# A change to a kernel

A Trainium2 kernel in raw Bass. Each change is traced through the code before it is run; then its result is given, and at the end why.

## The kernel

This version passes the check below. Parts that the changes do not touch are left out, as marked.

~~~python
from collections import namedtuple
from contextlib import ExitStack, contextmanager
import numpy as np
import concourse.bass as bass
from concourse import mybir
from concourse.alu_op_type import AluOpType as ALU
F32 = mybir.dt.float32
F16 = mybir.dt.float16
BF16 = mybir.dt.bfloat16
U32 = mybir.dt.uint32
I32 = mybir.dt.int32
ACT = mybir.ActivationFunctionType
X = mybir.AxisListType.X
P = 128
B, T, C, CC, TC = 16, 256, 128, 64, 64
TILES = B * T // P
H = 16
HID = 512
K4 = HID // P
# ... lines 20 to 26 left out
ROW = 2 * C + 1 + E
class Prog:
    def __init__(self, nc, ctx, io):
        self.nc, self.ctx, self.io = nc, ctx, io
        self.turn, self.old = 0, []
    def sb(self, name, shape, dt=F32, ctx=None):
        return (ctx or self.ctx).enter_context(self.nc.sbuf_tensor(name, shape, dt))
    def sem(self, name):
        return self.nc.alloc_semaphore(name)
# ... lines 36 to 42 left out
        before = self.nc.snapshot_sems()
# ... lines 44 to 58 left out
    for _ in range(products):
# ... lines 60 to 63 left out
    pr.ident = pr.sb("ident", [P, P])
    pr.ident16 = pr.sb("ident16", [P, P], F16)
    pr.identb = pr.sb("identb", [P, P], BF16)
    pr.hide_later = pr.sb("hide_later", [P, 4, P], BF16)
    pr.pow_half = pr.sb("pow_half", [P, 8])
    pr.pow_one = pr.sb("pow_one", [P, 8])
    pr.ones = pr.sb("ones", [P, P])
# ... lines 71 to 84 left out
    pr.first = pr.sb("first", [P, 8])
# ... lines 86 to 90 left out
class LayerNorm:
    def __init__(self, pr, name, tiles, mem, twice=False, add=False, old=None):
        self.nc, self.tiles, self.twice, self.add = pr.nc, tiles, twice, add
        if old:
            self.stat, self.mv, self.tmp, self.rstd = old.stat, old.mv, old.tmp, old.rstd
        else:
            self.stat = pr.sb(name + "_stat", [P, tiles, 6], F32, mem)
            self.mv = pr.sb(name + "_mv", [P, tiles, 2], F32, mem)
            self.tmp = pr.sb(name + "_tmp", [P, 3, tiles], F32, mem)
            self.rstd = pr.sb(name + "_rstd", [P, tiles], F32, mem)
        self.pow_half, self.pow_one = pr.pow_half, pr.pow_one
        self.stats_done, self.aggr_done = pr.sem(name + "_stats"), pr.sem(name + "_aggr")
        self.var_ready, self.rstd_ready = pr.sem(name + "_var"), pr.sem(name + "_rstd")
        if twice:
            self.pow_done = pr.sem(name + "_pow")
    def vector_stats(self, n, src, rows=P):
        v, tiles = self.nc.vector, self.tiles
# ... lines 108 to 119 left out
    def gpsimd_rstd(self, n, rows=P):
        g = self.nc.gpsimd
        mv, tmp, r = self.mv[0:rows], self.tmp[0:rows], self.rstd[0:rows, :]
        half, minus = self.pow_half[0:rows, 0:self.tiles], self.pow_one[0:rows, 0:self.tiles]
        if self.add:
            g.wait_ge(self.aggr_done, n + 1)
            g.tensor_scalar(tmp[:, 0, :], mv[:, :, 1], EPS, None, ALU.add).then_inc(self.var_ready, 1)
        g.wait_ge(self.var_ready, n + 1)
        if not self.twice:
            g.tensor_tensor(r, tmp[:, 0, :], half, ALU.pow).then_inc(self.rstd_ready, 1)
            return
        g.tensor_tensor(tmp[:, 1, :], tmp[:, 0, :], minus, ALU.pow)
        g.tensor_tensor(r, tmp[:, 0, :], half, ALU.pow).then_inc(self.pow_done, 1)
        g.wait_ge(self.pow_done, 4 * n + 1)
        g.tensor_tensor(tmp[:, 2, :], mv[:, :, 1], tmp[:, 1, :], ALU.mult).then_inc(self.pow_done, 1)
        g.wait_ge(self.pow_done, 4 * n + 2)
        g.tensor_scalar(tmp[:, 2, :], tmp[:, 2, :], EPS, None, ALU.add).then_inc(self.pow_done, 1)
        g.wait_ge(self.pow_done, 4 * n + 3)
        g.tensor_tensor(tmp[:, 1, :], tmp[:, 2, :], half, ALU.pow).then_inc(self.pow_done, 1)
        g.wait_ge(self.pow_done, 4 * n + 4)
        g.tensor_tensor(r, r, tmp[:, 1, :], ALU.mult).then_inc(self.rstd_ready, 1)
# ... lines 141 to 147 left out
class Weights:
    def __init__(self, pr, mem, tag):
        self.pr, self.mem, self.tag, self.tiles, self.loads = pr, mem, tag, {}, []
        self.sem = pr.sem(tag + "_w")
# ... lines 152 to 164 left out
class Ring:
    def __init__(self, size):
        self.size, self.uses, self.place, self.drain = size, [], {}, {}
        self.drained = {"a": 0, "v": 0}
# ... lines 169 to 175 left out
    def full(self, use):
        return self.place[use] + 1
# ... lines 178 to 180 left out
def l0_attention(pr, mem, ffn, meanwhile):
    nc, io, psum = pr.nc, pr.io, pr.psum
    D, G, W = 8, 4, 32
# ... lines 184 to 186 left out
    U, M, NV = 10, 8, 5
# ... lines 188 to 195 left out
    res = pr.sb("a_res", [P, 2, C], F32, mem)
# ... lines 197 to 226 left out
    nm = pr.sb("a_nm", [P, 2, 4, 2, G], F16, mem)
# ... lines 228 to 238 left out
    pro_full, pro_a, pro_v = (pr.sem("a_pro_" + x) for x in ("full", "a", "v"))
# ... lines 240 to 243 left out
    SLOT = {"z": -28, "q0": -20, "q1": -16, "v": -14, "k": -15, "qk0": -24, "kc": -13, "ck": -23, "cv": -13,
            "qk1": -22, "nm": -3, "e0": 12, "e1": 13, "e2": 13, "e3": 18, "e4": 20}
    MAXIMA = {m: m - (12 if m < 5 else 11) for m in range(M)}
    FIRST, LAST = -4, B + 1
    def batches(n, u, slots):
        pairs = [(part, *divmod(U * n + u - slot, U)) for part, slot in slots.items()]
# ... lines 250 to 254 left out
    ring = Ring(2)
# ... lines 256 to 278 left out
        bank = bank_of(use)
# ... lines 280 to 354 left out
    def tensor_scores(n, u):
# ... lines 356 to 360 left out
        first = score_bank(n, u)
# ... lines 362 to 389 left out
    def tensor_max(n, m):
# ... lines 391 to 400 left out
        first = max_bank(n, m)
# ... lines 402 to 457 left out
        for m, batch in first_maxima(n, u):
# ... lines 459 to 465 left out
        for m, batch in last_maxima(n, u):
# ... lines 467 to 521 left out
        bank = bank_of(use)
# ... lines 523 to 574 left out
        for m, batch in first_maxima(n, u):
# ... lines 576 to 579 left out
        for m, batch in last_maxima(n, u):
            vector_max(batch, m)
        for k, batch in batches(n, u, {0: -38, 1: -29}):
# ... lines 583 to 588 left out
        bank = bank_of(use)
# ... lines 590 to 617 left out
    def scalar_scores(n, u):
# ... lines 619 to 623 left out
        first = score_bank(n, u)
# ... lines 625 to 635 left out
        for use, batch in batches(n, u, {0: 9, 1: 11, 2: 12}):
            scalar_values(batch, use)
        for t, batch in batches(n, u, {0: -22, 1: -21}):
# ... lines 639 to 675 left out
        for _, batch in batches(n, u, {0: -34}):
            ln.gpsimd_rstd(batch)
        for _, batch in batches(n, u, {0: -30}):
            gpsimd_context(batch)
        for t, batch in batches(n, u, {0: -21, 1: -18, 2: -17}):
# ... lines 681 to 690 left out
    tail, last = U * B + 3, U * (B + 1)
# ... lines 692 to 699 left out
class FirstFfn:
    def __init__(self, pr, mem):
        self.nc, self.io, self.x = pr.nc, pr.io, pr.x
        w = self.w = Weights(pr, mem, "f")
        for name in ("w1_s", "w2_s", "h1_s", "h2_s"):
            w.add(name, [P, K4], (None, pr.io["L0_ffn_" + name]))
        w.add("w3_s", [P, C], (None, pr.io["L0_ffn_w3_s"].partition_broadcast(P)))
        self.start = w.start
        self.shapes = {"w1_w": [P, HID], "w2_w": [P, HID], "h1_w": [P, K4, HID], "h2_w": [P, K4, HID], "w3_w": [P, K4, C]}
        self.parts = {x: [pr.sb(f"f_{x}{half}", shape, F16, mem) for half in "hl"] for x, shape in self.shapes.items()}
        self.z = [pr.sb(f"f_z{i}", [P, 4, C], F32, mem) for i in range(2)]
        self.ln = LayerNorm(pr, "f_ln", 4, mem)
        self.high, self.low, self.z_ready, self.pro_full = (
            pr.sem("f_" + x) for x in ("high", "low", "z", "pro_full"))
        self.pieces = [("w1_w", None), ("w2_w", None), *(("h1_w", k) for k in range(K4)),
                       *(("h2_w", k) for k in range(K4)), ("w3_w", None)]
    def stage(self, mem):
        self.w.mem = mem
        for name, shape in self.shapes.items():
            self.w.add(name, shape, (None, self.io["L0_ffn_" + name]))
    def free_tiles(self):
        return [m[:, :, :].bitcast(F32) for x in ("h1_w", "h2_w") for m in self.parts[x]]
# ... lines 722 to 729 left out
    def vector_normed(self, n, k):
        tokens = self.x[:, 4 * n:4 * n + 4, :]
# ... lines 732 to 737 left out
def l0_ffn(pr, mem, early, before, after, meanwhile):
    nc, psum = pr.nc, pr.psum
    w, parts, z, ln, z_ready, pro_full = early.w, early.parts, early.z, early.ln, early.z_ready, early.pro_full
# ... lines 741 to 745 left out
    gate, whole, zT, res = spare[0:2], spare[2:4], [], pr.xo[:, 24:28, :]
# ... lines 747 to 753 left out
    full, act_done, gated, low_done = (pr.sem("f_" + x) for x in ("full", "act", "gated", "lows"))
    y_full, y_out, added = (pr.sem("f_" + x) for x in ("y_full", "y_out", "added"))
    NB = TILES // 4
    SLOTS = 16
    LAST = SLOTS - 2
# ... lines 759 to 761 left out
    after.tokens_done, after.sums_free, after.done = added, y_out, LAST
# ... lines 763 to 772 left out
        ring = (0, 1, 4) if n == NB - 1 else (0, 1, 2, 3)
        return psum[:, ring[u % len(ring)], :]
    def tensor_product(n, u):
        p, bank = n % 2, bank_of(n, u)
# ... lines 777 to 805 left out
        bank = psum[:, 4, :]
# ... lines 807 to 816 left out
        bank = psum[:, 6, :]
# ... lines 818 to 848 left out
        bank = bank_of(n, 2 * m + 1)
# ... lines 850 to 864 left out
    def vector_closing(n):
        tokens = pr.x[:, 4 * n:4 * n + 4, :]
# ... lines 867 to 911 left out
        m, bank, out = u % 4, bank_of(n, u), outputs(u, n)
# ... lines 913 to 970 left out
def mha_ffn(pr, mem, tag, w, dst, tiles, old, before, meanwhile, after=None, routing=None):
# ... lines 972 to 977 left out
    res = pr.sb(tag + "_res", [P, 4, C], F32, mem)
    ln = LayerNorm(pr, tag + "_ln", 4, mem, old=old)
    z_ready, pro_full, zT_ready = (pr.sem(f"{tag}_{x}") for x in ("z", "pro_full", "zT"))
    full, act_done, y_full, y_out, added = (pr.sem(f"{tag}_{x}") for x in ("full", "act", "y_full", "y_out", "added"))
    if routing:
        added, routing.before = routing.added, before
    NB, SLOTS = TILES // 4, 4
    LAST = NB + 2 if routing else NB
# ... lines 986 to 988 left out
        after.tokens_done, after.banks_free, after.banks_free_at, after.done = added, act_done, 4 * NB, -2
# ... lines 990 to 1031 left out
        bank, to = psum[:, 4, :], slice(t * P, t * P + P)
# ... lines 1033 to 1045 left out
    def vector_closing(n):
        tokens = dst[:, 4 * n:4 * n + 4, :]
# ... lines 1048 to 1058 left out
    def vector_normed(n, k):
        tokens = src[:, 4 * n:4 * n + 4, :]
# ... lines 1061 to 1111 left out
    def scalar_program():
        for n in range(-1, LAST + 1):
            for slot in range(SLOTS):
                if 0 <= n < NB:
                    scalar_hidden(n, slot)
                if 0 <= n + 1 < NB and slot == PRO:
                    nc.scalar.wait_ge(pro_full, n + 2)
                    if n >= 1:
                        nc.scalar.wait_ge(full, 4 * n)
# ... lines 1121 to 1156 left out
    def sync_program():
        for n in range(NB):
            routing.sync_store(n)
        for p in range(3):
            nc.sync.wait_ge(routing.there[p], 64 * len(range(p, NB, 3)))
# ... lines 1162 to 1168 left out
class SelfAttention:
    U, G, D = 8, 4, 32
    SLOT = {"z": -18, "q0": -16, "k0": -16, "q1": -14, "k1": -14, "v0": -12, "v1": -12, "o": 22, "nm": -2}
# ... lines 1172 to 1175 left out
    FIRST_MAX, FIRST, LAST = -9, -28, 8 * (B - 1) + 16
# ... lines 1177 to 1180 left out
    OUTS = 1
    SCALE = float(D) ** -0.5
    def __init__(self, pr, mem, tag, w):
        self.pr, self.nc, self.w, self.tag = pr, pr.nc, w, tag
        G, H2 = self.G, range(3)
        sb = lambda name, shape, dt=F32: pr.sb(f"{tag}_{name}", shape, dt, mem)
        self.z = [sb(f"z{i}", [P, 2, C]) for i in range(2)]
        self.zi = sb("zi", [P, 2, C])
        self.zT = [sb("zTx", [P, T]), sb("zTy", [P, T])]
        self.zTh = [sb("zTxh", [P, T], F16), sb("zTyh", [P, T], F16)]
        self.zTl = [sb("zTxl", [P, T], F16), sb("zTyl", [P, T], F16)]
        self.halves = {x: [sb(f"{x}{half}", [P, HID], F16) for half in "hl"] for x in ("wq", "wk", "wv")}
        self.QT = [[sb(f"QT{half}{i}", [P, G, T], F16) for half in "hl"] for i in H2]
        self.KT = [[sb(f"KT{half}{i}", [P, G, T], F16) for half in "hl"] for i in H2]
        self.V = [sb(f"V{i}", [P, 2, HID]) for i in H2]
        self.nm = sb("nm", [P, 2, P], F16)
        self.group_row = sb("group_row", [P, G, P], F16)
        self.group_col = sb("group_col", [P, G, self.D])
        self.group = sb("group", [P, G])
        self.ln_in = LayerNorm(pr, tag + "_lni", 2, mem, twice=True)
        self.ln_x = LayerNorm(pr, tag + "_lnx", 2, mem)
        sem = lambda name: pr.sem(f"{tag}_{name}")
        self.split_high, self.split_low, self.z_there = sem("split_high"), sem("split_low"), sem("z_there")
        self.u_done, self.u_ready, self.z_ready, self.z_low = sem("u_done"), sem("u_ready"), sem("z"), sem("z_low")
        self.pro_full, self.pro_a, self.pro_v, self.high = sem("pro_full"), sem("pro_a"), sem("pro_v"), sem("high")
        self.max_full, self.max_done = sem("max_full"), sem("max")
        self.st_full, self.exp_done, self.sel_done = sem("st_full"), sem("exp"), sem("sel")
        self.sums_done, self.av_done, self.num_out = sem("sums_done"), sem("av"), sem("num")
        self.sums_out = sem("sums_out")
        self.rden_done, self.rb_there, self.oT_ready = sem("rden"), sem("rb"), sem("oT")
        self.biased, self.xo_done, self.x_done = sem("biased"), sem("xo_done"), sem("x_done")
        self.prepared = sem("prepared")
        self.ring, self.highs = Ring(2), {}
        for s in range(self.FIRST, self.LAST + 1):
            for use in self.parts(s, self.SLOT):
                self.ring.add(use, "v" if use[0][0] in "qk" else "a")
                if use[0][0] in "qk":
                    self.highs[use] = len(self.highs) + 1
# ... lines 1219 to 1221 left out
        sb = lambda name, shape, dt=F32: self.pr.sb(f"{self.tag}_{name}", shape, dt, mem)
# ... lines 1223 to 1225 left out
        self.res = sb("res", [P, 2, C])
    def parts(self, s, slots):
        pairs = [(part, *divmod(s - slot, self.U)) for part, slot in slots.items()]
        early = [(part, n) for part in slots if part in self.EARLY for n in (B - 2, B - 1) if s == self.U * n + self.EARLY[part]]
        if "o" in slots and s == self.U * (B - 3) + self.SOONER:
            early.append(("o", B - 3))
        return [(part, batch) for part, batch, rest in pairs
                if rest == 0 and 0 <= batch < B and (batch < B - 2 or part not in self.EARLY)
                and (part, batch) != ("o", B - 3)] + early
# ... lines 1235 to 1238 left out
    def tokens(self, m, n):
        return m[:, 2 * n:2 * n + 2, :]
    def row2(self, name):
        return self.w[name][:, :].unsqueeze(1).to_broadcast([P, 2, C])
    def vector_prepare(self):
        v, G, done = self.nc.vector, self.G, self.prepared
# ... lines 1245 to 1252 left out
    def gpsimd_split(self, i):
# ... lines 1254 to 1259 left out
        g.tensor_tensor(low[:, :], self.w[x][:, :], high[:, :], ALU.subtract).then_inc(self.split_low, 1)
# ... lines 1261 to 1266 left out
    def tensor_projection(self, use):
        t, (part, n) = self.nc.tensor, use
        kind, bank = part[0], self.bank_of(use)
        if self.ring.before(use):
            self.tensor_drained(self.ring.before(use))
        if part == "z":
# ... lines 1273 to 1275 left out
            inst.then_inc(self.pro_full, 1)
        elif kind in "qk":
# ... lines 1278 to 1290 left out
            inst.then_inc(self.pro_full, 1)
        elif kind == "v":
# ... lines 1293 to 1295 left out
            t.matmul(bank, self.zTl[1][:, rows], wh[:, :], start=False, stop=True).then_inc(self.pro_full, 1)
        elif part == "nm":
# ... lines 1298 to 1300 left out
            inst.then_inc(self.pro_full, 1)
        else:
            t.wait_ge(self.oT_ready, n + 1)
# ... lines 1304 to 1307 left out
            inst.then_inc(self.pro_full, 1)
    def tensor_block(self, s):
        t, psum, U, D = self.nc.tensor, self.pr.psum, self.U, self.D
# ... lines 1311 to 1315 left out
        if scores:
            if u == 0:
                self.tensor_drained(("nm", n))
# ... lines 1319 to 1388 left out
    def vector_normed(self, n, k):
# ... lines 1390 to 1394 left out
        elif k == 1:
            if n:
                v.wait_ge(self.u_ready, n)
            self.ln_in.vector_normalise(n, self.zi, self.tokens(self.pr.x, n)).then_inc(self.u_done, 1)
# ... lines 1399 to 1401 left out
        else:
            if n >= 2:
                v.wait_ge(self.pro_full, self.ring.full(("z", n - 2)))
            self.ln_x.vector_normalise(n, self.z[n % 2], un).then_inc(self.z_ready, 1)
    def vector_max(self, n, m):
        v, (g, e) = self.nc.vector, divmod(m, 2)
        v.wait_ge(self.max_full, self.U * n + m + 1)
        if m == 0 and n:
            v.wait_ge(self.pro_full, self.ring.full(("nm", n - 1)))
# ... lines 1411 to 1413 left out
    def vector_low(self, use):
# ... lines 1415 to 1418 left out
        self.nc.vector.tensor_tensor(groups(low), self.bank_of(use), groups(high), ALU.subtract).then_inc(self.pro_v, 1)
    def vector_output(self, n):
# ... lines 1421 to 1423 left out
        v.tensor_tensor(out, out, self.res[:, :, :], ALU.add).then_inc(self.xo_done, 1)
# ... lines 1425 to 1434 left out
    def vector_scaled(self, n):
        v = self.nc.vector
        v.wait_ge(self.rb_there, 64 * (n + 1))
        v.wait_ge(self.num_out, 2 * (n + 1))
        if n:
            v.wait_ge(self.pro_full, self.ring.full(("o", n - 1)))
        v.tensor_tensor(self.oT[:, :, :], self.num[n % 2][:, :, :], self.rb[:, :, :], ALU.mult).then_inc(self.oT_ready, 1)
# ... lines 1442 to 1448 left out
        for part, n in self.parts(s, self.VECTOR):
# ... lines 1450 to 1457 left out
    def scalar_projection(self, use):
        a, (part, n), bank = self.nc.scalar, use, self.bank_of(use)
        a.wait_ge(self.pro_full, self.ring.full(use))
# ... lines 1461 to 1469 left out
        elif part[0] in "qk":
# ... lines 1471 to 1476 left out
        else:
            if n:
                a.wait_ge(self.xo_done, n)
            a.activation(self.res[:, :, :].rearrange("p t c -> p (t c)"), bank[:, 0:T], ACT.Copy).then_inc(self.pro_a, 1)
    def scalar_scores(self, unit):
# ... lines 1482 to 1485 left out
        first = self.score_bank(unit)
        a.activation(self.prob[unit % 4][:, :, :], self.pr.psum[:, first:first + 2, :], ACT.Exp,
                     scale=self.SCALE).then_inc(self.exp_done, 1)
    def scalar_values(self, n, half):
        a = self.nc.scalar
        a.wait_ge(self.av_done, self.G * n + 2 * half + 2)
        if n >= 2:
            a.wait_ge(self.oT_ready, n - 1)
# ... lines 1494 to 1504 left out
        for _, n in self.parts(s, {0: 10}):
# ... lines 1506 to 1521 left out
    def gpsimd_unnormed(self, n):
        g, zi = self.nc.gpsimd, self.zi[:, :, :]
        g.wait_ge(self.u_done, 2 * n + 1)
        g.tensor_tensor(zi, zi, self.row2("g"), ALU.mult).then_inc(self.u_done, 1)
        g.wait_ge(self.u_done, 2 * n + 2)
        g.tensor_tensor(self.tokens(self.pr.u, n), zi, self.row2("b"), ALU.add).then_inc(self.u_ready, 1)
    def gpsimd_low(self, n):
        g = self.nc.gpsimd
        g.wait_ge(self.z_there, n + 1)
        if n:
            g.wait_ge(self.pro_full, self.ring.full(("v1", n - 1)))
# ... lines 1533 to 1536 left out
        self.nc.gpsimd.tensor_tensor(self.tokens(self.pr.xo, n), self.tokens(self.pr.u, n), self.row2("li1_b"),
                                     ALU.add).then_inc(self.biased, 1)
    def gpsimd_output(self, n):
        g, un = self.nc.gpsimd, self.tokens(self.pr.u, n)
        g.wait_ge(self.xo_done, n + 1)
        g.tensor_tensor(un, un, self.tokens(self.pr.xo, n), ALU.add).then_inc(self.x_done, 1)
    def gpsimd_slot(self, s):
        for _, n in self.parts(s, {"low": -17}):
# ... lines 1545 to 1547 left out
        for part, n in self.parts(s, {"in": -28, "unnormed": -24, "x": -21, "biased": 20, "output": 23}):
            if part == "in":
                self.ln_in.gpsimd_rstd(n)
            elif part == "unnormed":
                self.gpsimd_unnormed(n)
            elif part == "x":
                self.ln_x.gpsimd_rstd(n)
            elif part == "biased":
                self.gpsimd_biased(n)
            else:
                self.gpsimd_output(n)
    def sync_program(self):
        y = self.nc.sync
        for n in range(B):
            y.wait_ge(self.rden_done, n + 1)
            if n:
                y.wait_ge(self.oT_ready, n)
            for g in range(self.G):
                y.dma_start(self.rb[:, g, :], self.rden[g:P:4, :].unsqueeze(1).to_broadcast([P // 4, 4, T])).then_inc(
                    self.rb_there, 16)
    def run(self):
# ... lines 1569 to 1575 left out
            if s == 32:
                self.pr.clear_old()
            self.gpsimd_slot(s)
# ... lines 1579 to 1594 stand in the diff
        G, H2 = self.G, range(2)
        sb = lambda name, shape, dt=F32: pr.sb(f"{tag}_{name}", shape, dt, mem)
        self.rden, self.res, self.more = sb("rden", [P, P]), sb("res", [P, 2, C]), sb("more", [P, 2, C])
        self.z = [sb(f"z{i}", [P, 2, C]) for i in H2]
        self.zc = [sb(f"zc{i}", [P, 1, CC]) for i in H2]
# ... lines 1600 to 1603 left out
        self.QT = [[sb(f"QT{half}{i}", [P, G, T], F16) for half in "hl"] for i in H2]
        self.KT = [[sb(f"KT{half}{i}", [P, G, TC], F16) for half in "hl"] for i in H2]
        self.V = [sb(f"V{i}", [P, H // 2, self.D]) for i in H2]
# ... lines 1607 to 1613 stand in the diff
        self.ln_in, self.ln_x, self.ln_c = (LayerNorm(pr, f"{tag}_ln{x}", tiles, mem, add=True)
                                            for x, tiles in (("i", 2), ("x", 2), ("c", 1)))
        sem = lambda name: pr.sem(f"{tag}_{name}")
        self.split_high, self.split_low, self.prepared = sem("split_high"), sem("split_low"), sem("prepared")
        self.u_done, self.u_ready, self.z_ready, self.z_low = sem("u_done"), sem("u_ready"), sem("z"), sem("z_low")
        self.pro_full, self.pro_a, self.pro_v, self.high = sem("pro_full"), sem("pro_a"), sem("pro_v"), sem("high")
# ... lines 1620 to 1625 stand in the diff
            for use in self.parts(s, self.SLOT):
                self.ring.add(use, "v" if use[0][0] in "qk" else "a")
                if use[0][0] in "qk":
                    self.highs[use] = len(self.highs) + 1
    def parts(self, s, slots):
        pairs = [(part, *divmod(s - slot, self.U)) for part, slot in slots.items()]
        return [(part, batch) for part, batch, rest in pairs if rest == 0 and 0 <= batch < B]
    def bank_of(self, use):
        return self.pr.psum[:, (6, 7)[self.ring.slot(use)], :]
    def tokens(self, m, n):
        return m[:, 2 * n:2 * n + 2, :]
    def row2(self, name):
        return self.w[name][:, :].unsqueeze(1).to_broadcast([P, 2, C])
    def maxima_at(self, s):
        if s == self.FIRST_MAXIMA:
            return [0]
        return [n for _, n in self.parts(s, {0: self.MAXIMA}) if n]
    def vector_prepare(self):
        v, G, done, low = self.nc.vector, self.G, self.prepared, slice(CC, P)
        v.memset(self.nm[:, :, :], 0.0)
# ... lines 1646 to 1656 left out
        v.tensor_copy(self.group_row[:, :, :], self.group[:, :].unsqueeze(2).to_broadcast([P, G, TC])).then_inc(done, 1)
    def gpsimd_split(self, i):
        g, x = self.nc.gpsimd, ("wq", "wk", "wv")[i]
# ... lines 1660 to 1669 stand in the diff
            self.nc.tensor.wait_ge(self.pro_a, count)
        else:
            self.nc.tensor.wait_ge(self.pro_v, count)
    def tensor_projection(self, use):
        t, (part, n) = self.nc.tensor, use
        bank = self.bank_of(use)
# ... lines 1676 to 1710 left out
        elif part == "nm":
            t.wait_ge(self.max_done, 2 * (n + 1))
# ... lines 1713 to 1723 stand in the diff
        self.tensor_drained(("k", n))
        if n:
# ... lines 1726 to 1737 left out
    def tensor_scores(self, n, e):
# ... lines 1739 to 1748 left out
        if e == 0:
            self.tensor_drained(("nm", n))
# ... lines 1751 to 1774 left out
    def tensor_sums(self, n):
        for e in range(2):
            prob = self.prob[(2 * n + e) % 3]
            for h in range(2):
                for b in range(4):
                    first = b % 2 * T + h * P
# ... lines 1781 to 1793 left out
    def vector_normed(self, n, k):
        v, un, ctx = self.nc.vector, self.tokens(self.pr.u, n), self.pr.ctx2[:, n:n + 1, :]
        if k == 0:
            if self.FIRST + self.U * n <= self.done:
# ... lines 1798 to 1807 left out
        elif k == 3:
            v.wait_ge(self.u_ready, n + 1)
            self.ln_x.vector_stats(n, un)
        else:
            if n >= 2:
                v.wait_ge(self.pro_full, self.ring.full(("z", n - 2)))
            self.ln_c.vector_normalise(n, self.zc[n % 2], ctx).then_inc(self.z_ready, 1)
            self.ln_x.vector_normalise(n, self.z[n % 2], un).then_inc(self.z_ready, 1)
    def vector_max(self, n):
        v = self.nc.vector
        v.wait_ge(self.max_full, n + 1)
        if n:
            v.wait_ge(self.pro_full, self.ring.full(("nm", n - 1)))
        for i in range(2):
            v.tensor_reduce(self.nm[:, i, :].rearrange("p (j r) -> p j r", r=32)[:, :, 0:self.G],
                            self.pr.psum[:, 0:4, i * T:i * T + T].rearrange("p j (g k) -> p j g k", g=self.G), X, ALU.max,
                            negate=True).then_inc(self.max_done, 1)
    def vector_low(self, use):
        part, n = use
# ... lines 1827 to 1830 left out
            (high, low), bank = (m[:, 2 * k:2 * k + 2, :].rearrange("p g t -> p (g t)") for m in self.QT[n % 2]), self.bank_of(use)
        self.nc.vector.wait_ge(self.high, self.highs[use])
        self.nc.vector.tensor_tensor(low, bank, high, ALU.subtract).then_inc(self.pro_v, 1)
# ... lines 1834 to 1842 stand in the diff
        if n:
            v.wait_ge(self.rb_there, 128 * n)
        v.wait_ge(self.num_out, 2 * (n + 1))
        v.reciprocal(self.rden[:, :], self.pr.psum[:, self.BANKS[0], T:T + P]).then_inc(self.rden_done, 1)
    def vector_scaled(self, n):
# ... lines 1848 to 1870 stand in the diff
        a.wait_ge(self.pro_full, self.ring.full(use))
        if part == "z":
            if n:
                a.wait_ge(self.z_low, n)
                a.wait_ge(self.pro_full, self.ring.full(("v", n - 1)))
            for tiles, rows, cols, gain, offset in ((self.cT, CC, slice(T, T + P), "gy", "by"), (self.zT, P, slice(0, T), "gx", "bx")):
                for to in tiles[0:2]:
                    inst = a.activation(to[0:rows, :], bank[0:rows, cols], ACT.Identity, bias=self.w[offset][:, :],
# ... lines 1879 to 1886 left out
        elif part == "v":
            a.activation(self.V[n % 2][:, :, :].rearrange("p i d -> p (i d)"), bank[:, 0:T], ACT.Copy).then_inc(self.pro_a, 1)
        elif part == "nm":
# ... lines 1890 to 1896 stand in the diff
        a.wait_ge(self.st_full, unit + 1)
        if unit >= 3:
            a.wait_ge(self.av_done, 2 * (n - 1 + e))
        a.activation(self.prob[unit % 3][:, :, :], self.pr.psum[:, 2 * e:2 * e + 2, :], ACT.Exp,
                     scale=self.SCALE).then_inc(self.exp_done, 1)
    def scalar_values(self, n, e):
        a = self.nc.scalar
        a.wait_ge(self.av_done, 2 * n + e + 1)
        if n >= 2:
            a.wait_ge(self.oT_ready, n - 1)
        a.activation(self.num[n % 2][:, 2 * e:2 * e + 2, :], self.pr.psum[:, self.BANKS[0]:self.BANKS[1] + 1, 0:T],
                     ACT.Copy).then_inc(self.num_out, 1)
    def scalar_slot(self, s):
        for e, n in self.parts(s, self.SCORES):
            self.scalar_scores(n, e)
        for e, n in self.parts(s, self.VALUES):
            self.scalar_values(n, e)
        for use in self.parts(s, self.COPIED):
            self.scalar_projection(use)
    def gpsimd_unnormed(self, n):
        g, zi = self.nc.gpsimd, self.zi[:, :, :]
        g.wait_ge(self.u_done, 2 * n + 1)
        g.tensor_tensor(zi, zi, self.row2("g"), ALU.mult).then_inc(self.u_done, 1)
        g.wait_ge(self.u_done, 2 * n + 2)
        g.tensor_tensor(self.tokens(self.pr.u, n), zi, self.row2("b"), ALU.add).then_inc(self.u_ready, 1)
    def gpsimd_low(self, n):
        g = self.nc.gpsimd
        g.wait_ge(self.pro_a, self.ring.drain[("z", n)][1])
        if n:
            g.wait_ge(self.pro_full, self.ring.full(("v", n - 1)))
        for (whole, high, low), rows in ((self.cT, slice(0, CC)), (self.zT, slice(0, P))):
            inst = g.tensor_tensor(low[rows, :], whole[rows, :], high[rows, :], ALU.subtract)
        inst.then_inc(self.z_low, 1)
    def gpsimd_output(self, n):
# ... lines 1931 to 1937 stand in the diff
        g.wait_ge(self.more_done, n + 1)
        g.tensor_tensor(x, x, self.more[:, :, :], ALU.add).then_inc(self.x_done, 1)
# ... lines 1940 to 1954 stand in the diff
            y.wait_ge(self.rden_done, n + 1)
            if n:
                y.wait_ge(self.oT_ready, n)
            for g in range(self.G):
                for h in range(2):
                    y.dma_start(self.rb[:, g, h * P:h * P + P],
# ... lines 1961 to 1975 left out
    pr.tokens_in = nc.dram_tensor("expert_in", [E * CAP + TILES * P, ROW], F32).ap()
    pr.empty = pr.sb("empty", [P, CT, ROW])
    spare = pr.sb("spare", [P, CT], I32)
    pr.spare, pr.empty_made, pr.cleared = spare, pr.sem("empty_made"), pr.sem("cleared")
def by_tile(rows, first, tiles=CT):
    return rows[first:first + tiles * P, :].rearrange("(t p) c -> p t c", p=P)
def clear_rows(pr):
    g, made = pr.nc.gpsimd, pr.empty_made
    g.iota(pr.spare[:, :], [[P, CT]], base=TILES * P, channel_multiplier=1).then_inc(made, 1)
    g.memset(pr.empty[:, :, :], 0.0).then_inc(made, 1)
    g.wait_ge(made, 2)
    g.tensor_copy(pr.empty[:, :, 2 * C], pr.spare[:, :]).then_inc(made, 1)
    pr.nc.sync.wait_ge(made, 3)
    for e in range(E):
        pr.nc.sync.dma_start(by_tile(pr.tokens_in, e * CAP), pr.empty[:, :, :]).then_inc(pr.cleared, 16)
class Gate:
    def __init__(self, pr, mem):
        self.pr, self.nc = pr, pr.nc
        sb = lambda name, dt=F32: pr.sb("gate_" + name, [P, E], dt, mem)
        self.w, self.b, self.high, self.rows = sb("w"), sb("b"), sb("high", F16), sb("rows", F16)
        self.loaded, self.cleared, self.split, self.ready = (pr.sem("gate_" + x) for x in ("loaded", "cleared", "split", "ready"))
# ... lines 1997 to 2000 left out
    def gpsimd_halves(self):
# ... lines 2002 to 2008 left out
        g.tensor_tensor(self.rows[32:33, :], self.b[32:33, :], self.high[32:33, :], ALU.subtract).then_inc(self.ready, 1)
        g.wait_ge(self.ready, 2)
class Routing:
    def __init__(self, pr, mem, dst, gate):
        self.gate = gate
        self.pr, self.nc, self.dst = pr, pr.nc, dst.rearrange("b (t p) c -> p (b t) c", p=P)
        self.out_rows = dst.rearrange("b t c -> (b t) c")
        io, sb, sem = pr.io, lambda name, shape, dt=F32: pr.sb("m_" + name, shape, dt, mem), lambda x: pr.sem("m_" + x)
        self.w1 = [sb(f"w1_{i}", [P, HID]) for i in range(3)]
        self.w2 = [sb(f"w2_{i}", [P, K4, C]) for i in range(2)]
        self.b1 = [sb(f"b1_{i}", [P, K4]) for i in range(3)]
        self.b2 = [sb(f"b2_{i}", [P, C]) for i in range(2)]
        self.all_ones = sb("all_ones", [P, P], F16)
        self.iota_i, self.iota_e = sb("iota_i", [P, 4, E], I32), sb("iota_e", [P, 4, E])
        self.token_i, self.token, self.own = sb("token_i", [P, TILES], I32), sb("token", [P, TILES]), sb("own", [P, TILES])
        self.earlier = sb("earlier", [P, P], F16)
        self.send = [sb(f"send{i}", [P, 4, ROW]) for i in range(3)]
        self.zT = sb("zT", [P, N4])
        self.pick, self.count, self.hot = sb("pick", [P, 4, E]), sb("count", [P, 4, E]), sb("hot", [P, 4, E], F16)
        self.top, self.idx, self.place, self.row = (sb(x, [P, 4]) for x in ("top", "idx", "place", "row"))
        self.carry, self.sum = [sb(f"carry{i}", [P, E], F16) for i in range(2)], sb("sum", [P, E])
        self.row_u = [sb(f"row_u{i}", [P, 4], U32) for i in range(3)]
        self.ln = LayerNorm(pr, "m_ln", 4, mem)
        self.first_in, self.second_in = sem("first_in"), sem("second_in")
        self.made, self.counted = sem("made"), sem("counted")
        self.added, self.z_ready, self.zT_full, self.zT_out, self.scored = (
            sem(x) for x in ("added", "z", "zT_full", "zT_out", "scored"))
        self.logits_read, self.route, self.place_full, self.masked, self.row_ready = (
            sem(x) for x in ("logits_read", "route", "place_full", "masked", "row_ready"))
        self.there = [sem(f"there{i}") for i in range(3)]
        self.x_stored = [sem(f"x_stored{i}") for i in range(3)]
    def part(self, n, first, size):
        return self.send[n % 3][:, :, first:first + size]
    def tokens(self, n):
        return self.part(n, C, C)
# ... lines 2044 to 2069 left out
    def gpsimd_prepare(self):
        g, made = self.nc.gpsimd, self.made
        g.iota(self.iota_i[:, :, :], [[0, 4], [1, E]], base=-E, channel_multiplier=0).then_inc(made, 1)
        g.iota(self.token_i[:, :], [[P, TILES]], base=0, channel_multiplier=1).then_inc(made, 1)
        g.affine_select(out=self.earlier[:, :], in_=self.pr.ones[:, :], compare_op=ALU.is_ge, fill=0.0, base=-1,
                        pattern=[[1, P]], channel_multiplier=-1).then_inc(made, 1)
        g.memset(self.all_ones[:, :], 1.0).then_inc(made, 1)
        self.gate.gpsimd_halves()
    def vector_prepare(self):
        v, counted = self.nc.vector, self.counted
        v.memset(self.carry[0][:, :], 0.0)
        v.wait_ge(self.made, 2)
# ... lines 2082 to 2086 left out
    def gpsimd_send(self, n, tiles):
# ... lines 2088 to 2091 left out
        for t in tiles:
            g.indirect_dma_start(out=self.pr.tokens_in,
                                 out_offset=bass.IndirectOffsetOnAxis(ap=self.row_u[p][:, t:t + 1], axis=0),
                                 in_=self.send[p][:, t, :], in_offset=None).then_inc(self.there[p], 16)
    def sync_store(self, n):
        y, p = self.nc.sync, n % 3
        y.wait_ge(self.added, n + 1)
        y.dma_start(self.dst[:, 4 * n:4 * n + 4, :], self.tokens(n)).then_inc(self.x_stored[p], 16)
    def vector_tokens(self, n, tokens, res):
        v, p = self.nc.vector, n % 3
        if n >= 3:
            v.wait_ge(self.there[p], 64 * (n // 3))
            v.wait_ge(self.x_stored[p], 16 * (n // 3))
        v.tensor_tensor(self.tokens(n), tokens, res, ALU.add).then_inc(self.added, 1)
    def vector_normed(self, n, k):
# ... lines 2107 to 2110 left out
        else:
            self.ln.vector_normalise(n, self.part(n, 0, C), self.tokens(n)).then_inc(self.z_ready, 1)
    def vector_first(self, n):
# ... lines 2114 to 2119 left out
        v.tensor_tensor(d, logits, self.wide(self.top), ALU.subtract).then_inc(self.logits_read, 1)
        v.wait_ge(self.logits_read, n + 1)
        v.scalar_tensor_tensor(pick, d, 0.0, self.iota_e[:, :, :], ALU.is_ge, ALU.mult).then_inc(route, 1)
# ... lines 2123 to 2130 left out
    def vector_second(self, n):
# ... lines 2132 to 2134 left out
        v.tensor_tensor(self.flat(self.count), self.pr.psum[:, 6, 0:4 * E], self.flat(self.hot), ALU.mult).then_inc(route, 1)
# ... lines 2136 to 2138 left out
        v.scalar_tensor_tensor(row, self.idx[:, :], float(CAP), place, ALU.mult, ALU.add).then_inc(route, 1)
        v.wait_ge(route, at_ + 9)
        v.tensor_tensor(row, row, self.four(self.token, n), ALU.subtract).then_inc(route, 1)
        v.wait_ge(route, at_ + 10)
        v.scalar_tensor_tensor(place, place, float(CAP), row, ALU.is_lt, ALU.mult).then_inc(self.masked, 1)
# ... lines 2144 to 2157 left out
        t, bank = self.nc.tensor, self.pr.psum[:, 7, :]
# ... lines 2159 to 2167 left out
    def tensor_place(self, n):
        t, bank, hot = self.nc.tensor, self.pr.psum[:, 6, :], self.hot
        if n == 0:
            t.wait_ge(self.made, 4)
# ... lines 2172 to 2185 left out
def experts(pr, mem, r):
# ... lines 2187 to 2207 left out
    def sync_first_tokens():
        z, rest = slice(0, C), slice(C, ROW)
        nc.sync.dma_start(xt[0][:, 0:3, z], by_tile(tokens_in, 0, 3)[:, :, z]).then_inc(half_there, 16)
        nc.sync.dma_start(xt[0][:, 3:CT, z], by_tile(tokens_in, 3 * P, 2)[:, :, z]).then_inc(tokens_there[0], 16)
        nc.sync.dma_start(xt[0][:, :, rest], by_tile(tokens_in, 0)[:, :, rest]).then_inc(rest_there, 16)
# ... lines 2213 to 2284 left out
    def vector_turn(n):
# ... lines 2286 to 2288 left out
        nc.vector.tensor_tensor(low[:, N4:CAP], psum[:, 1, 0:CAP - N4], high[:, N4:CAP], ALU.subtract).then_inc(xT_out, 1)
    def vector_weights(n):
        nc.vector.wait_ge(w1_high, n + 1)
        nc.vector.tensor_tensor(w1l[n % 2][:, :], w1[n % 3][:, :], w1h[n % 2][:, :], ALU.subtract).then_inc(w1_low, 1)
# ... lines 2293 to 2380 left out
def program(nc, io, out, per):
    with ExitStack() as ctx:
        pr = Prog(nc, ctx, io)
        pr.psum = ctx.enter_context(nc.psum_tensor("psum", [P, 8, 512], F32))
        pr.x = pr.sb("x_sb", [P, TILES, C])
        pr.ctxT = pr.sb("ctxT", [CC, B, TC])
        pr.ctx2 = pr.sb("ctx2", [P, B, CC])
        pr.x_in = [pr.sem(f"x_in{i}") for i in range(8)]
        pr.ctxT_in, pr.ctx2_in = pr.sem("ctxT_in"), pr.sem("ctx2_in")
# ... lines 2390 to 2402 left out
        with pr.phase() as b_outer:
# ... lines 2404 to 2416 left out
                b_stage.run()
            pr.old += nc.allocated_since(known)
            with ExitStack() as c_outer:
                c = mha_weights(pr, c_outer, "c", "a2", "ln2")
                cf = mha_ffn_weights(pr, c_outer, "cf", "a2")
                gate = Gate(pr, c_outer)
                free = [b[x] for x in ("wq", "wk", "wv")]
                def load_c():
                    nc.sync.wait_ge(b_stage.st_full, b_stage.units)
                    c.start(nc.sync)
                    cf.start(nc.sync)
                    gate.start()
                with ExitStack() as mem:
                    c_stage = CrossAttention(pr, mem, "c", c, f.free_tiles())
                    mha_ffn(pr, mem, "bf", bf, pr.u, free, f.ln, b_stage, load_c, after=c_stage)
                    c_stage.run()
                routing = Routing(pr, c_outer, out, gate)
                def load_routing():
                    nc.sync.wait_ge(c_stage.x_done, B)
                    routing.sync_prepare()
                with ExitStack() as mem:
                    mha_ffn(pr, mem, "cf", cf, pr.x, free, f.ln, c_stage, load_routing, routing=routing)
                experts(pr, c_outer, routing)
        return per
def by_chunk(v):
    return np.ascontiguousarray(v.reshape(-1, P, *v.shape[1:]).swapaxes(0, 1))
def ffn_layout(k, v):
    if k.endswith("_w"):
        v = by_chunk(v.T)
        return np.ascontiguousarray(v[:, 0]) if v.shape[1] == 1 else v
    return v if k.endswith("w3_s") else by_chunk(v)
def layout(inputs):
    a = {k: np.ascontiguousarray(v) for k, v in inputs.items()}
    for k, v in list(a.items()):
        if k.startswith("L0_ffn_"):
            a[k] = ffn_layout(k, v)
        elif k[-3:] in ("_wq", "_wk", "_wv"):
            a[k] = np.ascontiguousarray(v.transpose(1, 0, 2).reshape(v.shape[1], -1))
        elif k.startswith("L0_xattn_") and k[-1] in "qk":
            a[k] = np.ascontiguousarray(v.reshape(*v.shape[:-1], 4, 4, -1).swapaxes(-3, -2).reshape(v.shape))
        elif k == "L1_xattn_a2_li1_w":
            heads = [(2 * e + b % 2) * 4 + 2 * (b // 2) + i for e in range(2) for i in range(2) for b in range(4)]
            a[k] = by_chunk(v.reshape(H, -1, C)[heads].reshape(v.shape))
        elif k.endswith(("li1_w", "li3_w", "li2_b")):
            a[k] = by_chunk(v)
    for k in ("w2", "b1", "b2"):
        v = a["L1_ffn_" + k].reshape(E, -1, P if k == "b1" else C)
        a["L1_ffn_" + k] = np.ascontiguousarray(
            v if k == "b2" else v.transpose(0, 2, 1) if k == "b1" else
            v.reshape(E, K4, P, C).transpose(0, 2, 1, 3).reshape(E, P, K4 * C))
# ... lines 2467 to 2470 left out
def kernel(**inputs):
# ... lines 2472 to 2475 left out
    for _ in range(2):
        nc = bacc.Bacc("TRN2", target_bir_lowering=False, num_devices=1)
        io = {k: nc.dram_tensor(f"in_{k}_dram", v.shape, mybir.dt.from_np(v.dtype), kind="ExternalInput").ap()
# ... lines 2479 to 2483 left out
~~~

## The check

Each version is built for the chip and then run in the instruction-level simulator with its race detector on. The run must end, and the outputs must be finite and agree with the reference within bounds. A version can fail by a data race, a semaphore race, a deadlock, NaN or inf, wrong values, a read of memory that it has not written, or a refusal by the build. The simulator fills memory that was never written with NaN and refuses most reads of bytes that still belong to an earlier tile. The race detector takes semaphore waits and drains, with what follows from them, as order. Queue order serves between TensorE's matmuls and transposes, except in the row-tile case below; on another engine it does not order a compute instruction's write after an earlier compute instruction's read, whatever the distance. It also counts as data races, when nothing orders them, two engines on one PSUM bank and 32-partition quadrant, reads included; two matmuls from different row tiles of one tiling mode into one bank and quadrant; and two Pool instructions in which different Q7 cores both read or both write the same 16 partitions, the cores being counted from each operand's start partition. A wait on an engine's compute instruction covers its earlier compute instructions. Most reads of SBUF or PSUM bytes last written under another tensor's name are refused, padding included.

## Change 1, to the kernel above

~~~diff
--- before.py
+++ after.py
@@ -1579,16 +1579,18 @@
         self.sync_program()
 class CrossAttention:
     U, G, D = 8, 4, 32
-    SLOT = {"v": -7, "z": -13, "o": 13, "nm": -2, "k": -10, "q0": -9, "q1": -9}
+    SLOT = {"v": -7, "z": -13, "o": 21, "nm": -2, "k": -10, "q0": -9, "q1": -9}
     COPIED = {**SLOT, "v": -6}
     SCORES, VALUES, MAXIMA, FIRST_MAXIMA = {0: 0, 1: 1}, {0: 2, 1: 4}, -5, -4
     BANKS = (4, 5)
-    FIRST, LAST = -25, 8 * (B - 1) + 17
+    OUTPUT, SCALED = 22, 12
+    NORMED, RSTD = {0: -33, 1: -26, 2: -18, 3: -18, 4: -15}, -32
+    FIRST, LAST = -29, 8 * (B - 1) + 22
     tail, steps, tail_vector, tail_gpsimd = 8 * B - 2, 8 * B - 1, 8 * B - 11, 8 * B - 9
     NORMS = {8 * B - 11: [(0, 0)], 8 * B - 9: [(0, 1)], 8 * B - 8: [(1, 0)], 8 * B - 4: [(1, 1)]}
     RSTDS = {8 * B - 9: [0], 8 * B - 7: [1]}
     units, values = 2 * B, 2 * B
-    OUTS = 2
+    OUTS = 1
     SCALE = float(D) ** -0.5
     def __init__(self, pr, mem, tag, w, tiles):
         self.pr, self.nc, self.w, self.tag = pr, pr.nc, w, tag
@@ -1607,7 +1609,9 @@
         self.nm = sb("nm", [P, 2, P], F16)
         self.nmT = [sb(f"nmT{i}", [P, T], F16) for i in H2]
         self.prob = [sb(f"prob{i}", [P, 2, 2 * T]) for i in range(3)]
-        *self.num, self.rb, self.oT = tiles
+        *self.num, self.rb, first = tiles
+        self.oT = [first, sb("oT1", [P, G, T])]
+        self.ones, self.offset_high, self.offset = (sb(x, [P, n], F16) for x, n in (("ones", P), ("offset_high", C), ("offset", C)))
         self.group_row = sb("group_row", [P, G, TC], F16)
         self.chosen = sb("chosen", [P, 2, 2, self.D])
         self.group = sb("group", [P, G])
@@ -1620,6 +1624,7 @@
         self.max_full, self.max_done = sem("max_full"), sem("max")
         self.st_full, self.exp_done, self.av_done, self.num_out = sem("st_full"), sem("exp"), sem("av"), sem("num")
         self.rden_done, self.rb_there, self.oT_ready = sem("rden"), sem("rb"), sem("oT")
+        self.offset_made, self.offset_there = sem("offset_made"), sem("offset_there")
         self.xo_done, self.more_done, self.x_done = sem("xo_done"), sem("more_done"), sem("x_done")
         self.ring, self.highs = Ring(2), {}
         for s in range(self.FIRST, self.LAST + 1):
@@ -1660,10 +1665,21 @@
         high, low = self.halves[x]
         if i == 0:
             self.w.arrived(g)
+            self.gpsimd_offset()
         rows = slice(0, P if x == "wq" else CC)
         g.tensor_copy(high[rows, :], self.w[x][:, :]).then_inc(self.split_high, 1)
         g.wait_ge(self.split_high, i + 1)
         g.tensor_tensor(low[rows, :], self.w[x][:, :], high[rows, :], ALU.subtract).then_inc(self.split_low, 1)
+    def gpsimd_offset(self):
+        g, made, there = self.nc.gpsimd, self.offset_made, self.offset_there
+        g.memset(self.ones[:, :], 1.0).then_inc(made, 1)
+        g.memset(self.offset[:, :], 0.0).then_inc(made, 1)
+        g.tensor_copy(self.offset_high[:, :], self.w["li1_b"][:, :]).then_inc(made, 1)
+        g.wait_ge(made, 3)
+        g.tensor_copy(self.offset[0:1, :], self.offset_high[0:1, :]).then_inc(there, 1)
+        g.tensor_tensor(self.offset[32:33, :], self.w["li1_b"][32:33, :], self.offset_high[32:33, :],
+                        ALU.subtract).then_inc(there, 1)
+        g.wait_ge(there, 2)
     def tensor_drained(self, use):
         engine, count = self.ring.drain[use]
         if engine == "a":
@@ -1713,11 +1729,16 @@
             for i in range(2):
                 inst = t.transpose(bank.bitcast(F16)[:, i * P:i * P + P], self.nm[:, i, :], self.pr.ident16[:, :])
         else:
+            if n == 0:
+                t.wait_ge(self.offset_there, 2)
             t.wait_ge(self.oT_ready, n + 1)
             for i in range(2):
+                t.matmul(bank[:, i * P:i * P + P], self.ones[:, :], self.offset[:, :], start=(i == 0), stop=False,
+                         skip_group_check=True)
+            for i in range(2):
                 for g in range(self.G):
-                    inst = t.matmul(bank[:, i * P:i * P + P], self.oT[:, g, i * P:i * P + P], self.w["li1"][:, g, :],
-                                    start=(i == 0 and g == 0), stop=(g == self.G - 1), skip_group_check=True)
+                    inst = t.matmul(bank[:, i * P:i * P + P], self.oT[n % 2][:, g, i * P:i * P + P], self.w["li1"][:, g, :],
+                                    start=False, stop=(g == self.G - 1), skip_group_check=True)
         inst.then_inc(self.pro_full, 1)
     def tensor_max(self, n):
         t, D, G = self.nc.tensor, self.D, self.G
@@ -1834,9 +1855,7 @@
     def output(self, v, n):
         out = self.tokens(self.pr.xo, n)
         v.wait_ge(self.pro_a, self.ring.drain[("o", n)][1])
-        v.tensor_tensor(out, self.res[:, :, :], self.row2("li1_b"), ALU.add).then_inc(self.xo_done, 1)
-        v.wait_ge(self.xo_done, 2 * n + 1)
-        v.tensor_tensor(out, out, self.tokens(self.pr.u, n), ALU.add).then_inc(self.xo_done, 1)
+        v.tensor_tensor(out, self.res[:, :, :], self.tokens(self.pr.u, n), ALU.add).then_inc(self.xo_done, 1)
     def vector_rden(self, n):
         v = self.nc.vector
         v.wait_ge(self.av_done, 2 * (n + 1))
@@ -1848,23 +1867,23 @@
         v = self.nc.vector
         v.wait_ge(self.rb_there, 128 * (n + 1))
         v.wait_ge(self.num_out, 2 * (n + 1))
-        if n:
-            v.wait_ge(self.pro_full, self.ring.full(("o", n - 1)))
-        v.tensor_tensor(self.oT[:, :, :], self.num[n % 2][:, :, :], self.rb[:, :, :], ALU.mult).then_inc(self.oT_ready, 1)
+        if n >= 2:
+            v.wait_ge(self.pro_full, self.ring.full(("o", n - 2)))
+        v.tensor_tensor(self.oT[n % 2][:, :, :], self.num[n % 2][:, :, :], self.rb[:, :, :], ALU.mult).then_inc(self.oT_ready, 1)
     def vector_slot(self, s):
         for n in self.maxima_at(s):
             self.vector_max(n)
         for use in self.parts(s, self.SLOT):
             if use[0][0] in "qk":
                 self.vector_low(use)
+        for _, n in self.parts(s, {0: self.SCALED}):
+            self.vector_scaled(n)
         for _, n in self.parts(s, {0: 5}):
             self.vector_rden(n)
-        for _, n in self.parts(s, {0: 9}):
-            self.vector_scaled(n)
-        if s == self.U * (B - 1) + 15:
+        if s == self.U * (B - 1) + self.OUTPUT:
             self.nc.vector.wait_ge(self.x_done, B - 1)
             self.output(self.nc.vector, B - 1)
-        for k, n in self.parts(s, {4: -18, 0: -25, 1: -23, 2: -20, 3: -20}):
+        for k, n in self.parts(s, self.NORMED) + ([(0, 0)] if s == self.FIRST else []):
             self.vector_normed(n, k)
     def scalar_projection(self, use):
         a, (part, n), bank = self.nc.scalar, use, self.bank_of(use)
@@ -1890,7 +1909,7 @@
             a.activation(self.nmT[n % 2][:, :], bank.bitcast(F16)[:, 0:T], ACT.Copy).then_inc(self.pro_a, 1)
         else:
             if n:
-                a.wait_ge(self.xo_done, 2 * n - 1)
+                a.wait_ge(self.xo_done, n)
             a.activation(self.res[:, :, :].rearrange("p t c -> p (t c)"), bank[:, 0:T], ACT.Copy).then_inc(self.pro_a, 1)
     def scalar_scores(self, n, e):
         a, unit = self.nc.scalar, 2 * n + e
@@ -1931,7 +1950,7 @@
         g, x = self.nc.gpsimd, self.tokens(self.pr.x, n)
         if n < B - 1:
             self.output(g, n)
-        g.wait_ge(self.xo_done, 2 * n + 2)
+        g.wait_ge(self.xo_done, n + 1)
         if n:
             g.wait_ge(self.x_done, n)
         g.tensor_tensor(self.more[:, :, :], self.tokens(self.pr.u, n), self.tokens(self.pr.xo, n), ALU.add).then_inc(self.more_done, 1)
@@ -1940,15 +1959,15 @@
     def gpsimd_slot(self, s):
         for _, n in self.parts(s, {0: -13}):
             self.gpsimd_low(n)
-        for _, n in self.parts(s, {0: -24}):
+        for _, n in self.parts(s, {0: self.RSTD}) + ([(0, 0)] if s == self.FIRST + 1 else []):
             self.ln_in.gpsimd_rstd(n)
-        for _, n in self.parts(s, {0: -22}):
+        for _, n in self.parts(s, {0: -23}):
             self.gpsimd_unnormed(n)
-        for _, n in self.parts(s, {0: -19}):
+        for _, n in self.parts(s, {0: self.OUTPUT}):
+            self.gpsimd_output(n)
+        for _, n in self.parts(s, {0: -17}):
+            self.ln_x.gpsimd_rstd(n)
             self.ln_c.gpsimd_rstd(n)
-            self.ln_x.gpsimd_rstd(n)
-        for _, n in self.parts(s, {0: 15}):
-            self.gpsimd_output(n)
     def sync_program(self):
         y = self.nc.sync
         for n in range(B):
~~~

### Trace

1. The diff, in order.
- Constants: `"o"` 13 to 21, `OUTPUT = 22`, `SCALED = 12`, `NORMED`, `RSTD`, `FIRST` -25 to -29, `LAST` 137 to 142, `OUTS` 2 to 1.
- Buffers: `oT` becomes two tiles (`first`, and a new 4096-byte tile); new F16 `ones` (256 bytes), `offset_high` (256) and `offset` (256).
- Semaphores: `offset_made` and `offset_there`.
- `gpsimd_split(0)` calls the new `gpsimd_offset`.
- `tensor_projection`, part `o`: two F16 matmuls open the bank, and the fp32 ones follow with `start=False`.
- `output`: one add, with no bias and one `xo_done` increment.
- `vector_scaled`: alternating `oT`. `vector_slot` and `gpsimd_slot`: new slots. The scalar and gpsimd waits on `xo_done` are rescaled.

2. `gpsimd_offset`. Two memsets and one copy raise `made` to 3, and `g.wait_ge(made, 3)` follows. Next come `offset[0:1]` and `offset[32:33]`. Could Q7 core shares collide? Counted from the start partition, core 0 serves partition 32 here, while core 2 served it in the memset and in the read of `li1_b`. The wait for 3 stands between them. The two row writes touch different partition groups, and `g.wait_ge(there, 2)` guards what follows. `li1_b` is readable because `self.w.arrived(g)` precedes the call. Every row of `offset` and `ones` is memset before use, so no unwritten byte is read. Subtracting F16 from F32 into F16 is the form `Gate.gpsimd_halves` prints. All operands are SBUF.

3. Output matmuls. `ones` is [128,128] and `offset` [128,128], with high in row 0, low in row 32 and zeros elsewhere. The product is high+low in every output row, which is the bias to far better than F16 accuracy.
Flags: i=0 has `start=True` and clears the whole 2 KiB bank's bits. i=1 has `start=False` and finds its columns clear, so it overwrites. The eight fp32 matmuls then find bits set and add. The Trainium skill's PSUM page states this rule for two column groups in one bank when only the first matmul carries the flag. The old reset at `g == 0` is gone, as it must be. At n=0 `t.wait_ge(self.offset_there, 2)` covers the writes of `offset`, and also the `ones` memset, earlier on the same engine.

4. `oT`. `*self.num, self.rb, first = tiles` takes four tiles: two `num`, one `rb`, one `first`. Scaled n is at 8n+12 and o n at 8n+21.
Scaled 0 at 12 writes oT[0]; scaled 1 at 20 writes oT[1]; o 0 at 21 reads oT[0]; scaled 2 at 28 waits for the fullness of o 0, issued at 21. Last: scaled 15 at 132 waits for o 13 (125), and o 15 is at 141. The wait of n-2 is enough for two buffers, and its source is always issued first.

5. `num`, `rb`, `rden`. Does the later scaling block a producer? Values n, at 8n+2 and 8n+4, wait for `oT_ready` n-1, from scaled n-2 at 8n-4: earlier. Sync for n+1 waits for `oT_ready` n+1, from scaled n at 8n+12, and for `rden` n+1 at 8n+13. Scaled is moved ahead of rden in a slot, but the residues are 4 and 5, so they never share one. `rden` n+1 waits for `rb_there` 128(n+1), whose DMAs depend on rden n and on scaled n-1. No cycle.

6. Ring. Residues modulo 8: v 1, z 3, o 5, nm 6, k 6, q 7. Since 13 and 21 are both 5, the cyclic order is the same, with o one batch later. Scalar drains in the order v 2, z 3, o 5, nm 6, agreeing with the counts that `ring.add` makes. The k after an o waits for its scalar drain, which waits for `xo_done` n, from the output of n-1 at 8n+14. That is earlier than 8n+21.

7. `xo_done`. Output n increments once; scalar for o n waits for n, so `res` is free; gpsimd waits for n+1. The last output is on VectorE at 120+22=142, equal to `LAST`, after `x_done` 15, so the increment by another engine is ordered after the first fifteen. `OUTS` becomes 1 to match. Its users are in left-out lines.

8. `ln_in` is the closest place. Stats of n+1 are at 8n-25, one slot after the normalisation of n at 8n-26; formerly the wait on `u_ready` lay between them. Can the new stats overwrite `stat`, `mv` or `rstd` too early?
`stat`: normalising n needs `rstd_ready`, which needs `aggr_done`, so the old aggregation has ended.
`rstd` and `tmp`: gpsimd waits for `aggr_done` n+2, a VectorE increment behind the normalisation, and that covers it.
`mv`: the aggregation must come after a wait on `stats_done` to cover the earlier normalisation. That semaphore exists, but the body of `vector_stats` is left out. A read-after-write between bn_stats and aggregation calls for that wait, so the place most likely holds.

9. First trip of the norms: k=0 of batch 0 would be at -33, below `FIRST`, hence the special entry at -29, with rstd at -28, normalise -26, unnormed -23, k=2 and 3 at -18, rstd -17, k=4 at -15, z at -13. Batch 1: -25, -24, -18. At slot -18 the dict gives k=1 of batch 1 first, waiting for `u_ready` 1, raised at gpsimd slot -23, before k=2 and 3 of batch 0. Gpsimd at -24 needs only stats at -25. No cycle. In the swapped rstd order, VectorE issues both statistics before needing either result.

10. The condition `self.FIRST + self.U * n <= self.done` no longer names the exact slot. With `done` = -2 it is true for n = 0..3 (-29..-5). The real slots are -29, -25, -17 and -9, and n=4 is at -1. Both select n ≤ 3, so the token wait still goes with the batches that need it.

11. Tail. `tail` stays 126 while `LAST` grows by five, so o 14 (133) and o 15 (141) now both fall after it, in banks 6 or 7. `cf` shares those banks through routing. How `mha_ffn` interleaves slots beyond `tail` and waits on `routing.before` is left out. Printed counts come from the ring and from `OUTS`, so nothing printed breaks, but this remains a real exposure.

12. Space and reuse. Growth is 4096+768 = 4864 bytes per partition, and the total cannot be formed. Tiles after `prob` shift, over memory of the previous stage, whose release is in left-out lines. `gpsimd_offset` writes only after `arrived`, where `gpsimd_split` already writes new tiles.

13. Weighing. Semaphore counts, accumulation bits, buffer distances and slot orders close. The riskiest new access is the write of `mv` for batch n+1 straight after the normalisation of batch n, closed by the wait that `stats_done` serves. The tail in `cf` and the space come next, unseen. The forecast is a pass.

Verdict before the run: it passes the check (chance of passing: 73 in 100).

### Result

The version failed with a data race.

~~~text
RaceCondition: Single-core race (core 0)
WRITE(c_oT1) without proper synchronization with prior op WRITE(cf_hT1) which is Activation instruction #1213, but this WRITE is only synchronized with Activation instructions through #1206.
Prior Instruction I-26206 : ACT Activation wait:S[cf_full]>=6 out=[dt.float32@cf_hT1_set+512:[[2048, 128], [1, 512]]] in=[dt.float32@psum_set+1024:[[4096, 128], [1, 512]], dt.float32@cf_w_b2_set+1:[[4, 128], [1, 1]], 1, 0] func=ActivationFunctionType.Gelu  update:S[cf_act]++1
Current Instruction I-25706 : DVE TensorTensor wait:S[c_pro_full]>=110 out=[dt.float32@c_oT1_set:[[1024, 128], [1, 1024]]] in=[dt.float32@f_h1_wl_set:[[1024, 128], [1, 1024]], dt.float32@f_h2_wh_set:[[1024, 128], [1, 1024]]] op=AluOpType.mult  update:S[c_oT]++1
~~~

## Trying a fix

The write of `c_oT1` waits for `c_pro_full` 110. Seven ring uses per batch make 112, so 110 is o 13 and the write is scaled 15, step 132, past `tail` 126: it is emitted inside `cf`. `c_oT1` came from `mem`, which closes before `mha_ffn` allocates `cf_hT1`; Activation #1213 writes those bytes and VectorE is ordered only through #1206. The line `self.oT = [first, sb("oT1", [P, G, T])]` set it off. `ones` and `offset` have the same slip: o 14 and o 15 read them at 133 and 141. A repair needs tiles that outlive `mem`. `FirstFfn` owns `z`, `w1_w` and `w2_w` beside the lent `h1_w` and `h2_w`; `cf` receives only its `ln`. Using them also restores the old layout of `mem`, where a move to its front would shift other tiles.

~~~diff
--- before.py
+++ after.py
@@ -1610,7 +1610,9 @@
         self.nmT = [sb(f"nmT{i}", [P, T], F16) for i in H2]
         self.prob = [sb(f"prob{i}", [P, 2, 2 * T]) for i in range(3)]
-        *self.num, self.rb, first = tiles
-        self.oT = [first, sb("oT1", [P, G, T])]
-        self.ones, self.offset_high, self.offset = (sb(x, [P, n], F16) for x, n in (("ones", P), ("offset_high", C), ("offset", C)))
+        *self.num, self.rb, first, early = tiles
+        self.oT = [[first[:, 0:2, :], first[:, 2:4, :]],
+                   [z[:, :, :].rearrange("p (g b) c -> p g (b c)", b=2) for z in early.z]]
+        self.ones, self.offset_high = (m[:, 0:P] for m in early.parts["w1_w"])
+        self.offset = early.parts["w2_w"][0][:, 0:C]
         self.group_row = sb("group_row", [P, G, TC], F16)
         self.chosen = sb("chosen", [P, 2, 2, self.D])
@@ -1738,5 +1740,5 @@
             for i in range(2):
                 for g in range(self.G):
-                    inst = t.matmul(bank[:, i * P:i * P + P], self.oT[n % 2][:, g, i * P:i * P + P], self.w["li1"][:, g, :],
+                    inst = t.matmul(bank[:, i * P:i * P + P], self.oT[n % 2][g // 2][:, g % 2, i * P:i * P + P], self.w["li1"][:, g, :],
                                     start=False, stop=(g == self.G - 1), skip_group_check=True)
         inst.then_inc(self.pro_full, 1)
@@ -1870,5 +1872,8 @@
         if n >= 2:
             v.wait_ge(self.pro_full, self.ring.full(("o", n - 2)))
-        v.tensor_tensor(self.oT[n % 2][:, :, :], self.num[n % 2][:, :, :], self.rb[:, :, :], ALU.mult).then_inc(self.oT_ready, 1)
+        for h in range(2):
+            part = slice(2 * h, 2 * h + 2)
+            inst = v.tensor_tensor(self.oT[n % 2][h], self.num[n % 2][:, part, :], self.rb[:, part, :], ALU.mult)
+        inst.then_inc(self.oT_ready, 1)
     def vector_slot(self, s):
         for n in self.maxima_at(s):
@@ -2447,5 +2452,5 @@
                     gate.start()
                 with ExitStack() as mem:
-                    c_stage = CrossAttention(pr, mem, "c", c, f.free_tiles())
+                    c_stage = CrossAttention(pr, mem, "c", c, f.free_tiles() + [f])
                     mha_ffn(pr, mem, "bf", bf, pr.u, free, f.ln, b_stage, load_c, after=c_stage)
                     c_stage.run()
~~~

No tile that the late output needs lies under `cf_hT1` any more. The increment on the second half covers the first, so `oT_ready` keeps its counts, and the space total falls to that of the passing kernel. The new risks are a left-out user of the first FFN's tiles, and a fault hidden behind this one: o 14 and o 15 now use banks 6 and 7 far into `cf`, where `Routing` uses them too. That second risk weighs most. Chance of passing: 66 in 100.

The patched version deadlocked.

~~~text
DeadlockException: Deadlock detected!
simulate(): machine quiescent with 27 timeline(s) still parked — deadlock:
  core 0 I-25130: parked on SemWait { wait: SyncWait { sync_type: semaphore, id: 211, ant_name: Some("c_x_done"), wait_mode: sem_ge_imm, wait_value: Some(16), wait_reg: None }, receive_overhead_ns: 0 }
  core 0 I-25236: parked on DeviceAcquire { device: Engine { engine: PE, component: WAIT_STAGE }, role: OTHER, parts: DeviceParts { mask: 65535, mode: 0 } }
  core 0 I-25236: parked on SemWait { wait: SyncWait { sync_type: semaphore, id: 149, ant_name: Some("c_pro_a"), wait_mode: sem_ge_imm, wait_value: Some(64), wait_reg: None }, receive_overhead_ns: 29 }
  core 0 I-25237: parked on DeviceAcquire { device: Engine { engine: PE, component: WAIT_STAGE }, role: OTHER, parts: DeviceParts { mask: 65535, mode: 0 } }
[cut]
~~~

### A second try, on top of the first

The race on `c_oT1` is gone; a deadlock that it hid shows. TensorE is parked on `c_pro_a` 64 and a wait for `c_x_done` 16 is parked; the message is cut. Parts v, z, o and nm give four scalar drains per batch, so 64 is the drain of o 15. For o 15 itself `before` is o 13, count 62; so the wait is likely `cf`'s, before banks 6 and 7. `"o": 21` put o 15 at step 141, past `tail` 126, instead of 133; likely the wait now precedes it in TensorE's order, so nothing can raise the count. A repair must issue the last outputs as early as before while o 13 still precedes o 14. Batches 14 and 15 therefore take the old slots 9, 13 and 15; the others keep the new ones.

~~~diff
--- before.py
+++ after.py
@@ -1586,5 +1586,6 @@
     OUTPUT, SCALED = 22, 12
     NORMED, RSTD = {0: -33, 1: -26, 2: -18, 3: -18, 4: -15}, -32
-    FIRST, LAST = -29, 8 * (B - 1) + 22
+    SOONER = {"scaled": 9, "o": 13, "output": 15}
+    FIRST, LAST = -29, 8 * (B - 1) + 17
     tail, steps, tail_vector, tail_gpsimd = 8 * B - 2, 8 * B - 1, 8 * B - 11, 8 * B - 9
     NORMS = {8 * B - 11: [(0, 0)], 8 * B - 9: [(0, 1)], 8 * B - 8: [(1, 0)], 8 * B - 4: [(1, 1)]}
@@ -1637,5 +1638,8 @@
     def parts(self, s, slots):
         pairs = [(part, *divmod(s - slot, self.U)) for part, slot in slots.items()]
-        return [(part, batch) for part, batch, rest in pairs if rest == 0 and 0 <= batch < B]
+        early = [(part, n) for part in slots if part in self.SOONER for n in (B - 2, B - 1)
+                 if s == self.U * n + self.SOONER[part]]
+        return [(part, batch) for part, batch, rest in pairs
+                if rest == 0 and 0 <= batch < B and (batch < B - 2 or part not in self.SOONER)] + early
     def bank_of(self, use):
         return self.pr.psum[:, (6, 7)[self.ring.slot(use)], :]
@@ -1882,9 +1886,9 @@
             if use[0][0] in "qk":
                 self.vector_low(use)
-        for _, n in self.parts(s, {0: self.SCALED}):
+        for _, n in self.parts(s, {"scaled": self.SCALED}):
             self.vector_scaled(n)
         for _, n in self.parts(s, {0: 5}):
             self.vector_rden(n)
-        if s == self.U * (B - 1) + self.OUTPUT:
+        if s == self.U * (B - 1) + self.SOONER["output"]:
             self.nc.vector.wait_ge(self.x_done, B - 1)
             self.output(self.nc.vector, B - 1)
@@ -1969,5 +1973,5 @@
         for _, n in self.parts(s, {0: -23}):
             self.gpsimd_unnormed(n)
-        for _, n in self.parts(s, {0: self.OUTPUT}):
+        for _, n in self.parts(s, {"output": self.OUTPUT}):
             self.gpsimd_output(n)
         for _, n in self.parts(s, {0: -17}):
~~~

Scaled 15, o 15 and output 15 return to 129, 133 and 135, where the passing kernel had them inside `cf`, and `LAST` returns to 137. At 125 o 13 comes before o 14, and outputs 13 and 14 follow at 126 and 127, so ring order, drains and `xo_done` agree. Two output uses in one step are new, as is a scalar wait at 125 on an output at 126; a left-out user of `OUTS` or of the norm slots may still object. Chance of passing: 77 in 100.

The patched version passed the check.

The run confirms both cures together; the patched version was not run on a chip. No run tested the hunks of the second patch alone, so it is unproven that the scaling and the output had to move with `o`. `ones` and `offset` moved too: both were on `mem` and are read past `tail`, but no message names a race on them. The first try's "A repair needs tiles that outlive `mem`" is too strong: `res` and `more` stay there. In the second, "must issue the last outputs as early as before" is too: preceding TensorE's wait suffices. That wait's place is a guess. Batches 14 and 15 give up the later slots.

## Why change 1 failed

The rule comes from the code: a tile used past `tail` must not share bytes with a tile that `cf` writes unordered with that use, and a tile that outlives `mem` and that `cf` does not write itself is safe from this. Being on `mem` is not a race by itself: `res` and `more` are on `mem` too and are used past `tail` in the kernel that passed. Before the change `oT` was one of `f.free_tiles()`, so its last scaling, at 129, was safe.

The deadlock has its own rule: one engine runs its instructions in order, so a wait for a count must come after every instruction of that engine on which the count depends. The drain of o 15 depends on TensorE's product, which the change moved eight steps later, while `tail` stayed at 126. The wait itself is in left-out lines, likely in `cf`. With o 15 at slot 133 the kernel passes, before the change and after the second patch, so that slot most likely comes before the wait.

A chip could be harmed: the Trainium skill's architecture page calls unsynced concurrent access to the same memory a real hazard, and two tiles still in use share bytes here.

The trace in hindsight. Step 4 failed. It wrote down scaled 15 at 132 and closed on reuse inside the stage: "The wait of n-2 is enough for two buffers". It never asked which stack owns the second buffer.

Step 11 saw that o 14 and o 15 now fall after `tail`, in banks that `cf` shares, and called it "a real exposure". The deadlock bears that out, though "nothing printed breaks" is false, since `oT1` is printed. Step 12 looked back to "memory of the previous stage" and not forward to `cf`.

Printed lines would have shown the danger to `oT1`: it comes from `sb` on `mem`, and `mem` closes after `c_stage.run()`, while the `cf` call takes a fresh `mem` together with `c_stage`. The exact overlap is shown only by the message, and so is the wait on `c_pro_a`. Step 13 ranked `mv` as the riskiest access wrongly, and the tail only after it. Its claim that the slot orders close is false too, as the deadlock shows. The patched version takes the tile and the F16 rows from the first FFN and brings the last two batches back to their old slots.

To carry over. When a change adds a tile to a stage whose last slots run inside the next stage, compare the last use of the tile with the close of the stack that owns it, not only with reuse inside the stage. If the use comes later, find out what the next stage writes on those bytes and whether that write is ordered with the use. When a change moves those last slots later, check that each engine still issues them before its own waits, in the next stage, on counts that depend on them.
